# A change to a kernel

A Trainium2 kernel in raw Bass. Each change is traced through the code before it is run; then its result is given, and at the end why.

## The inputs

From the reference program:

~~~python
kernel_name = 'mk_adaln_ffn_d2_seqx_r8_7a10b1'
~~~

The reference program's inputs, by name, type and shape:

~~~text
x: float32 [128, 32, 128]
cond_8: float32 [128, 8]
L0_cond_W_base: float32 [128, 128]
L0_cond_b_base: float32 [128]
L0_cond_As: float32 [8, 16, 128]
L0_cond_Bs: float32 [8, 128, 16]
L0_ffn_weight: float32 [128, 128]
L0_ffn_gamma: float32 [128]
L0_ffn_beta: float32 [128]
L1_cond_skill_gate: float32 [8, 128, 512]
L1_cond_skill_up: float32 [8, 128, 512]
L1_cond_skill_down: float32 [8, 512, 128]
L1_cond_shared_gate: float32 [128, 512]
L1_cond_shared_up: float32 [128, 512]
L1_cond_shared_down: float32 [512, 128]
L1_ffn_w_gate: float32 [384, 128]
L1_ffn_w_up: float32 [384, 128]
L1_ffn_w_down: float32 [128, 384]
~~~

## The kernel

This version passes the check below. Parts that the changes do not touch are left out, as marked.

~~~python
from contextlib import ExitStack
import concourse.bass as bass
from concourse import mybir
F32 = mybir.dt.float32
F32R = mybir.dt.float32r
BF16 = mybir.dt.bfloat16
I32 = mybir.dt.int32
I16 = mybir.dt.int16
U16 = mybir.dt.uint16
U32 = mybir.dt.uint32
ALU = mybir.AluOpType
ACT = mybir.ActivationFunctionType
X = mybir.AxisListType.X
ADD, SUB, MUL = ALU.add, ALU.subtract, ALU.mult
T = 32
E = 8
SL = 8
NT = 39
NSLOT = SL * NT
XR = 4
RM = 12582912.0
J0 = 2
EARLY = J0 + 3
class Queue:
    def __init__(self, sem):
        self.sem, self.n, self.items = sem, 0, []
    def do(self, fn, *waits, sig=True):
        self.n += bool(sig)
        self.items.append((waits, fn, self.sem if sig else None, 1))
        return (self.sem, self.n)
    def dma(self, fn, sem, count, *waits):
        self.items.append((waits, fn, sem, 16))
        return (sem, 16 * count)
    def wait(self, *waits):
        self.items.append((waits, None, None, 0))
    def emit(self, eng):
        seen = {}
        for waits, fn, sem, by in self.items:
            for s, v in waits:
                if v > seen.get(s.name, 0):
                    eng.wait_ge(s, v)
                    seen[s.name] = v
            if fn is not None:
                ins = fn(eng)
                if sem is not None:
                    ins.then_inc(sem, by)
def program(nc, x, cond, Wb, bb, As, Bs, fw, gamma, beta, sg, su, sd, hg, hu, hd, wg, wu, wd, out):
    ctx = ExitStack()
    with ctx:
        base = 16512
        off = [base]
        def at(name, shape, dt, o=None):
            n = 2 if dt in (BF16, I16, U16) else 4
            for d in shape[1:]:
                n *= d
            n = (n + 31) // 32 * 32
            if o is None:
                o = off[0]
                off[0] += n
            assert o + n <= 229344, (name, o + n)
            return nc.alloc_sbuf_tensor_at(name, shape, dt, offset=o)
        def sem(name):
            return ctx.enter_context(nc.semaphore(name))
        ps = ctx.enter_context(nc.psum_tensor("ps", [128, 4096], F32))
# ... lines 65 to 67 left out
        WQ = at("WQ", [128, 9, 128], F32)
        S = at("S", [128, 192], F32)
        S4 = at("S4", [128, 48], F32)
        etI = at("etI", [1, 2, 40], I32)
        ordI = at("ordI", [1, NSLOT], I32)
        sidx = at("sidx", [128, 8], U32)
        R1 = off[0]
        WD = at("WD", [128, 2, E * 512], F32R)
        Wr = at("Wr", [128, 3, 2, 2, 512], F32R)
        RX = off[0]
        XT = at("XT", [128, 2, T, 128], F32R)
        C = at("C", [128, T, 128], F32)
        RH = off[0]
        Gb = at("Gb", [128, 2, 512], F32)
        HbS = at("HbS", [128, 4, 512], F32)
        Hh = at("Hh", [128, 4, 512], F32R)
        Hl = at("Hl", [128, 4, 512], F32R)
        RQ = off[0]
        xg = at("xg", [128, XR, 2, SL * T], F32R)
        Yb = at("Yb", [128, 4, 2, 128], F32)
        off[0] = RQ + 24576
        tern = at("tern", [128, 128], BF16)
        SHh = [at(f"SHh{m}", [128, 512], F32R) for m in range(2)]
        SHl = [at(f"SHl{m}", [128, 512], F32R) for m in range(2)]
        SD = at("SD", [128, 2, 512], F32R)
# ... lines 93 to 119 left out
        etF = at("etF", [1, 40], F32)
        ST = at("ST", [128, 2, 8], F32)
        KC = at("KC", [128, 8], F32)
# ... lines 123 to 129 left out
        BT = at("BT", [128, 128], F32)
# ... lines 131 to 141 left out
        U = at("U", [128, 3, 4096], F32, R1 + 49152)
        G = at("G", [128, 3, 4096], F32, RH)
        tS = at("tS", [128, 4, 1024], F32, R1)
        U_i = at("U_i", [128, 3, 4096], I16, R1)
        UA = at("UA", [128, 12, 1024], I16, R1 + 16384)
# ... lines 147 to 151 left out
        wscr = nc.dram_tensor("wscr", (E * 128, 2048), F32, kind="Internal").ap()
        yscr = nc.dram_tensor("yscr", (SL * NT, 4096), F32, kind="Internal").ap()
        pe, act, dve, pool, sp = (Queue(sem(n)) for n in ("s_pe", "s_act", "s_dve", "s_pool", "s_sp"))
        def tr(o_, i_, id_):
            return lambda e: e.transpose(o_, i_, id_)
        def mm(o_, l, r, start, stop):
            return lambda e: e.matmul(o_, l, r, start=start, stop=stop, skip_group_check=True)
        def cp(o_, i_):
            return lambda e: e.tensor_copy(o_, i_)
        def acp(o_, i_, func=ACT.Copy, **kw):
            return lambda e: e.activation(o_, i_, func, **kw)
        def tt(o_, a, b, op):
            return lambda e: e.tensor_tensor(o_, a, b, op)
        def ts(o_, a, s1, s2, op0, op1=ALU.bypass):
            return lambda e: e.tensor_scalar(o_, a, s1, s2, op0, op1)
        def stt(o_, a, s, b, op0, op1):
            return lambda e: e.scalar_tensor_tensor(out=o_, in0=a, scalar=s, in1=b, op0=op0, op1=op1)
        def red(o_, i_, op, absv=False):
            return lambda e: e.tensor_reduce(o_, i_, X, op, apply_absolute_value=absv)
        def split(src, hi, lo, *waits, free=()):
            a = act.do(acp(hi, src), *waits, *free)
            return a, dve.do(tt(lo, src, hi.bitcast(F32), SUB), a, *waits, *free)
        s_in = [sem(f"s_in{i}") for i in range(8)]
        s_wst = [sem(f"s_wst{i}") for i in range(4)]
# ... lines 176 to 178 left out
        NG = 2 * E
        NR = NG + 3
        def load_w(n):
# ... lines 182 to 192 left out
            else:
                l_stg[n] = sp.dma(lambda e: e.dma_start(dst, src), s_wd[n - NR], 1)
        def opt(d, k):
            return (d[k],) if k in d else ()
        d_rm = dve.do(lambda e: e.memset(S4[:, 36:37], RM))
        d_one = dve.do(lambda e: e.memset(S4[0:1, 40:41], 1.0))
        RMC = S4[:, 36:37]
# ... lines 200 to 204 left out
        for a_, b_ in ((0, 4), (4, 8), (8, 16), (16, 24), (24, 32)):
# ... lines 206 to 218 left out
        k_bc = pool.do(lambda e: e.iota(bcI[:, :], pattern=[[0, 1]], base=0, channel_multiplier=1))
        k0 = pool.do(lambda e: e.memset(tri[:, :], 1.0))
        k_id = pool.do(lambda e: e.affine_select(out=identF[:, :], in_=identF[:, :], compare_op=ALU.not_equal, fill=1.0,
                                                 base=0, pattern=[[-1, 128]], channel_multiplier=1), k0)
        k_tri = pool.do(lambda e: e.affine_select(out=tri[:, :], in_=tri[:, :], compare_op=ALU.is_gt, fill=0.0,
                                                  base=0, pattern=[[1, 128]], channel_multiplier=-1), k0)
        k_ctr = pool.do(ts(ctr[:, :], identF[:, :], 1.0, -1.0 / 128, MUL, ADD), k_id)
        k_kc = pool.do(lambda e: e.memset(KC[:, 0:4], -0.5))
        k_kd = pool.do(lambda e: e.memset(KC[:, 4:5], 1.0 / 128))
        nw, nd = 0, NR
        w_out = {}
        def split_w(count):
            nonlocal nw, nd
            for n in range(nw, min(nw + count, NR)):
                b = n % 8
                if n < NG:
                    hi, lo, free = wst[:, n % 4, 0, :], wst[:, n % 4, 1, :], opt(w_out, n - 4)
                else:
                    m = n - NG
                    hi, lo, free = (SHh[m][:, :], SHl[m][:, :], ()) if m < 2 else (SD[:, 0, :], SD[:, 1, :], ())
                a = act.do(acp(hi, stg[:, b, :]), l_stg[n], *free)
                stg_free[n] = pool.do(tt(lo, stg[:, b, :], hi.bitcast(F32), SUB), a)
                if n < NG:
                    w_out[n] = sp.dma(lambda e, n=n: e.dma_start(
                        wscr[128 * (n // 2):128 * (n // 2) + 128, 1024 * (n % 2):1024 * (n % 2) + 1024],
                        wst[:, n % 4, :, :].bitcast(F32).rearrange("p a h -> p (a h)")), s_wst[n % 4], n // 4 + 1, stg_free[n])
# ... lines 245 to 250 left out
        def split_d(e_):
            ws = slice(512 * e_, 512 * e_ + 512)
            hi, lo = WD[:, 0, ws], WD[:, 1, ws]
            a = act.do(acp(hi, wdr[:, e_, :]), l_stg[NR + e_])
            return pool.do(tt(lo, wdr[:, e_, :], hi.bitcast(F32), SUB), a)
        tok = {}
        def route():
# ... lines 258 to 261 left out
            p_ = pe.do(tr(bank[6][:, 384:512], w2r[:, :], identF[:, :]), a, k_id)
            tok["w2"] = dve.do(cp(w2T[:, :], bank[6][:, 384:512]), p_)
            d_ = dve.do(lambda e: e.reciprocal(S[:, 14:15], S[:, 13:14]), c_e)
            d_ = dve.do(ts(S[:, 16:24], S[:, 16:24], S[:, 14:15], None, MUL), d_)
            a = dve.do(cp(iof[:, :], ioi[:, :]), k_io8)
            d_ = dve.do(lambda e: e.max(S[:, 24:32], S[:, 16:24]), d_)
            yield
            d_i = dve.do(lambda e: e.max_index(sidx[:, :], S[:, 24:32], S[:, 16:24]), d_)
            d_ = dve.do(tt(S[:, 32:33], S[:, 24:25], S[:, 25:26], ADD), d_)
            dve.do(cp(S[:, 40:42], sidx[:, 0:2]), d_i)
            d_ = dve.do(lambda e: e.reciprocal(S[:, 33:34], S[:, 32:33]), d_)
            d2 = (dve.sem, dve.n - 1)
            dve.do(ts(S[:, 48:56], iof[:, 0:8], S[:, 40:41], None, ALU.is_equal), d2)
            d_ = dve.do(ts(S[:, 34:36], S[:, 24:26], S[:, 33:34], None, MUL), d_)
# ... lines 276 to 279 left out
            yield True
            pe.do(mm(bank[6][:, 0:8], tri[:, :], S[:, 64:72], True, True), d4, k_tri, sig=False)
            p_ = pe.do(mm(bank[6][:, 8:16], ones[:, :], S[:, 64:72], True, True))
            yield True
            dve.do(cp(S[:, 72:80], bank[6][:, 0:8]), p_)
            d_ = dve.do(ts(S[:, 80:88], bank[6][:, 8:16], 1.0 / SL, 0.5 - 0.5 / SL, MUL, ADD), p_)
            yield
            d_f = dve.do(red(S[:, 10:11], fwr[:, :], ADD, True), l_fw)
            d_ = dve.do(ts(S[:, 80:88], S[:, 80:88], RM, RM, ADD, SUB), d_)
            yield
            d_ = dve.do(cp(S[:, 88:96], S[:, 80:88]), d_)
            yield
            for i in range(1, E):
                d_ = dve.do(tt(S[:, 88 + i:89 + i], S[:, 87 + i:88 + i], S[:, 88 + i:89 + i], ADD), d_)
                yield
            d_ = dve.do(tt(S[:, 96:104], S[:, 88:96], S[:, 80:88], SUB), d_)
            d5 = dve.do(ts(etF[:, 0:NT], iof[0:1, 0:NT], S[0:1, 88:89], None, ALU.is_ge))
            yield
            d_ = dve.do(stt(S[:, 96:104], S[:, 96:104], float(SL), S[:, 72:80], MUL, ADD), d_)
            yield True
            p_f = pe.do(mm(bank[6][:, 16:17], ones[:, :], S[:, 10:11], True, True), d_f)
            for i in range(1, E - 1):
                yield
                d5 = dve.do(stt(etF[:, 0:NT], iof[0:1, 0:NT], S[0:1, 88 + i:89 + i], etF[:, 0:NT], ALU.is_ge, ADD), d5)
                if i < 3:
                    k = 48 if i == 1 else 56
                    d_ = dve.do(tt(S[:, k:k + 8], S[:, k:k + 8], S[:, 96:104], MUL), d_)
                if i == 3:
                    d_ = dve.do(red(S[:, 42:44].rearrange("p (k a) -> p k a", a=1),
                                    S[:, 48:64].rearrange("p (k e) -> p k e", k=2), ADD), d_)
                if i == 4:
                    for p in range(4):
                        tok["sidx"] = dve.do(ts(sidx[:, 2 * p:2 * p + 2], S[:, 42:44], 4.0, float(p), MUL, ADD), d_)
            yield
            dve.do(ts(tmpP[:, :], iof[:, :], S[:, 42:43], None, ALU.is_equal), d_)
            dve.do(ts(etI[:, 0, 0:NT], etF[:, 0:NT], 512.0, None, MUL), d5)
            tok["et"] = dve.do(ts(etI[:, 1, 0:NT], etF[:, 0:NT], 128.0, None, MUL), d5)
            yield True
            dve.do(cp(bcF[:, :], bcI[:, :]), k_bc)
            d_P = dve.do(stt(Pm[:, :], iof[:, :], S[:, 43:44], tmpP[:, :], ALU.is_equal, ADD), (dve.sem, dve.n - 1))
            yield
            d_ = dve.do(ts(S[:, 44:45], bank[6][:, 16:17], 0.7 / 16384, None, MUL), p_f)
            yield
            d6 = dve.do(ts(S[:, 45:46], S[:, 44:45], -1.0, None, MUL), d_)
            dve.do(ts(tpos[:, :], fwr[:, :], S[:, 44:45], None, ALU.is_gt), d_)
            yield
            d_ = dve.do(ts(tneg[:, :], fwr[:, :], S[:, 45:46], None, ALU.is_lt), d6)
            yield True
            p_ = pe.do(mm(bank[6][0:1, 0:NSLOT], bcF[:, :], Pm[:, :], True, True), d_P)
            d7 = dve.do(tt(tsc[:, :], tpos[:, :], tneg[:, :], ADD), d_)
            d_ = dve.do(tt(tpos[:, :], tpos[:, :], tneg[:, :], SUB), d_)
            yield
            d7 = dve.do(red(S[:, 46:47], tsc[:, :], ADD), d7)
# ... lines 333 to 336 left out
            yield True
            tok["ord"] = dve.do(cp(ordI[:, :], bank[6][0:1, 0:NSLOT]), p_)
            yield True
            pe.do(mm(bank[6][:, 18:20], ones[:, :], S[:, 46:48], True, True), d_, tok["ord"], sig=False)
            p_ = pe.do(tr(bank[6][:, 384:512], tpos[:, :], identF[:, :]), tok["w2"])
            yield True
            d_ = dve.do(ts(S[:, 140:141], bank[6][:, 18:19], 1.0, None, ALU.max), p_)
            tok["tern"] = dve.do(cp(tern[:, :], bank[6][:, 384:512]), p_)
            yield
            d_ = dve.do(lambda e: e.reciprocal(S[:, 141:142], S[:, 140:141]), d_)
# ... lines 347 to 350 left out
        def fill(k=1):
            nonlocal held
            for _ in range(k):
                if not held:
                    held = bool(next(routing, True))
# ... lines 356 to 360 left out
        def cols(j):
            return slice(512 * j, 512 * j + 512)
        def hidden(i):
            if 0 <= i < 8:
                b = i % 3
                pe.do(mm(A1, AsTh[:, :], xTh[:, b, :], True, False), a_xh[i], d_ws[1], *opt(d_hs, i - 1), sig=False)
                pe.do(mm(A1, AsTl[:, :], xTh[:, b, :], False, False), sig=False)
                p_h[i] = pe.do(mm(A1, AsTh[:, :], xTl[:, b, :], False, True), d_xl[i])
                d_hs[i] = dve.do(tt(hs[:, i % 2, :].rearrange("p (t b) -> p t b", t=4), A1.rearrange("p (t b) -> p t b", t=4),
                                    w2T[:, :].rearrange("p (a b) -> p a b", a=1).broadcast_to([128, 4, 128]), MUL),
                                 p_h[i], tok["w2"], *opt(p_z, i - 2))
        def rows():
            for k in range(3):
                p_ = pe.do(mm(AZ[:, k:k + 1], grow[0:1, k, :], S4[0:1, 40:41], True, True), l_gb, d_one, sig=(k == 2))
            d_ = dve.do(cp(S[:, 8:10], AZ[:, 0:2]), p_)
            d_bb = dve.do(cp(S[:, 143:144], AZ[:, 2:3]), p_)
            p_ = pe.do(mm(AV[:, 0:128], bsr[:, :], ctr[:, :], True, True), l_bs)
            tok["bt"] = act.do(acp(BT[:, :], AV[:, 0:128]), p_)
            p_ = pe.do(mm(AZ[:, 8:9], ctr[:, :], S[:, 143:144], True, True), d_bb)
            tok["bc"] = act.do(acp(KC[:, 5:6], AZ[:, 8:9]), p_)
            tok["gb"] = dve.do(tt(KC[:, 6:7], KC[:, 5:6], S[:, 8:9], MUL), tok["bc"])
        def norm_in(i):
            if 0 <= i < 8:
                b = i % 3
                pe.do(mm(AZ, WbTh[:, :], xTh[:, b, :], True, False), a_ws[0], tok["bc"], *opt(a_zg, i - 1), sig=False)
                pe.do(mm(AZ, WbTl[:, :], xTh[:, b, :], False, False), d_ws[0], sig=False)
                pe.do(mm(AZ, WbTh[:, :], xTl[:, b, :], False, False), sig=False)
                p_z[i] = pe.do(mm(AZ, BT[:, :], hs[:, i % 2, :], False, True), tok["bt"], d_hs[i])
                a_sq[i] = act.do(acp(sq[:, i % 2, :], AZ, ACT.Square, bias=KC[:, 5:6]), p_z[i], *opt(p_v, i - 2))
                a_zg[i] = act.do(acp(xnT[:, cols(i)], AZ, ACT.Identity, scale=S[:, 8:9], bias=KC[:, 6:7]), p_z[i], tok["gb"])
        SPLITS = (0, 2, 2, 3, 3, 2, 2, 2, 0, 3, 0, 0)
        for n in range(12):
# ... lines 393 to 430 left out
            if 0 <= i < 8:
                B = AR[i % 2]
# ... lines 433 to 446 left out
        a_wm = (act.sem, act.n)
        d_w01, d_sidx, d_ord, d_et = tok["w01"], tok["sidx"], tok["ord"], tok["et"]
        d_ = dve.do(red(S[:, 180:181], S[:, 184:192], ALU.max), *d_red.values())
        def turn_max(src, B, d_):
            return pe.do(tr(B[0:1, 0:128], src, identF[:, :]), d_)
        def top_max(B, k, p_):
            return dve.do(red(S4[0:1, 41 + k:42 + k], B[0:1, 0:128], ALU.max), p_)
        def spread_max(B, k, d_):
            return pe.do(mm(B[:, 128:129], S4[0:1, 40:41].broadcast_to([1, 128]), S4[0:1, 41 + k:42 + k], True, True), d_, d_one)
        def keep_warm(k, B, w_, x_, *waits):
            for _ in range(k):
                pe.do(mm(B, w_, x_, True, True), *waits, sig=False)
        def allmax(src, B, k, d_, *busy):
            def warm(i):
                if busy:
                    keep_warm(busy[0][i], *busy[1:])
            warm(0)
            p_ = turn_max(src, B, d_)
            warm(1)
            p_ = spread_max(B, k, top_max(B, k, p_))
            warm(2)
            return p_
        k_ = allmax(S[:, 180:181], bank[6], 0, d_, (12, 1, 7), bank[2], WbTh[:, :], xTh[:, 0, :])
        d_ = dve.do(ts(S[:, 182:183], bank[6][:, 128:129], 1e-8, 1.0 / 127, ALU.max, MUL), k_)
        dve.do(lambda e: e.reciprocal(S[:, 183:184], S[:, 182:183]), d_)
        d_sa = dve.do(tt(S[:, 180:181], S[:, 182:183], S[:, 142:143], MUL), d_)
        a_q, p_q, d_q, d_qt = {}, {}, {}, {}
        lastA = (pe.sem, pe.n), (act.sem, act.n)
        fP = {}
        def quant(j):
            c = slice(512 * j, 512 * j + 512)
            a_q[j] = act.do(acp(xnT[:, c], xnT[:, c], ACT.Identity, scale=S[:, 183:184], bias=RMC), d_sa, d_rm)
            d_qt[j] = dve.do(ts(qT[:, c], xnT[:, c], RM, None, SUB), a_q[j], *lastA)
        def product(j):
            c = slice(512 * j, 512 * j + 512)
            for t in range(4):
                p_ = pe.do(mm(bank[5 + j % 3][:, 128 * t:128 * t + 128], qT[:, c][:, 128 * t:128 * t + 128], tern[:, :],
                              True, True), d_qt[j], *opt(fP, j - 3), sig=(t == 3))
            p_q[j] = p_
        def add_x(j):
            xj = X1w[:, 512 * j:512 * j + 512]
            d_q[j] = dve.do(stt(xj, bank[5 + j % 3], S[:, 180:181], xj, MUL, ADD), p_q[j])
        d_xt = []
        def turn_x(j):
            B = bank[5 + j % 3]
            for t in range(4):
                p_ = pe.do(tr(B[:, 128 * t:128 * t + 128], X1[:, 4 * j + t, :], identF[:, :]),
                           d_q[j], sig=(t == 3))
            hi, lo = (XT[:, a, 4 * j:4 * j + 4, :].rearrange("p t b -> p (t b)") for a in range(2))
            a = act.do(acp(hi, B), p_, *lastA, k_wm, d_ord)
            d_ = dve.do(tt(lo, B, hi.bitcast(F32), SUB), a)
            fP[j] = d_
            d_xt.append(d_)
        BG, BU, BY, BX = (bank[0], bank[1]), (bank[2], bank[3]), (bank[4], bank[5]), (bank[6], bank[7])
        fG, fU, fY, fX = [lastA, lastA], [lastA, lastA], [lastA, lastA], [(), ()]
        HK = 4 * J0
        d_hb, p_up, a_up, p_dn, h_lo, d_y, k_g, d_k = {}, {}, {}, {}, {}, {}, {}, {}
        d_c, a_k = [], {}
        free1 = (*lastA, k_wm, d_ord, *w_out.values())
        def place(n):
            return (n if n < HK else n + 2) % 4
        def shared_up(n, *free):
            j, q, b = n // 4, n % 4, n % 2
            xh, xl = (XT[:, a, 4 * j:4 * j + 4, :].rearrange("p t b -> p (t b)") for a in range(2))
            ws = slice(128 * q, 128 * q + 128)
            for m, B in ((0, BG[b]), (1, BU[b])):
                pe.do(mm(B, SHh[m][:, ws], xh, True, False), d_xt[j], k_wm, a_wm, *(fG[b], fU[b])[m], sig=False)
                pe.do(mm(B, SHl[m][:, ws], xh, False, False), sig=False)
                p_up[n] = pe.do(mm(B, SHh[m][:, ws], xl, False, True))
                if m == 0:
                    a_up[n] = act.do(acp(Gb[:, b, :], B, ACT.Gelu_apprx_tanh), p_up[n], *opt(d_hb, n - 2), *free)
                    fG[b] = (a_up[n],)
        def shared_hidden(n, *free):
            d_hb[n] = dve.do(tt(HbS[:, place(n), :], Gb[:, n % 2, :], BU[n % 2], MUL), p_up[n], a_up[n], *opt(h_lo, n - 4), *free)
            fU[n % 2] = (d_hb[n],)
        def shared_split(n, eng, *free):
            a = act.do(acp(Hh[:, place(n), :], HbS[:, place(n), :]), d_hb[n], *opt(p_dn, n - 4), *free)
            h_lo[n] = eng.do(tt(Hl[:, place(n), :], HbS[:, place(n), :], Hh[:, place(n), :].bitcast(F32), SUB), a)
        def flat(A, j, a=0, b=4):
            return A[:, 4 * j + a:4 * j + b, :].rearrange("p t c -> p (t c)")
        def shared_down(m):
            j, q = m // 4, m % 4
            k = 0 if j < J0 else j % 2
            B, ws = BY[k], slice(128 * q, 128 * q + 128)
            hi, lo = Hh[:, place(m), :], Hl[:, place(m), :]
            pe.do(mm(B, SD[:, 0, ws], hi, q == 0, False), h_lo[m], *fY[k], sig=False)
            pe.do(mm(B, SD[:, 1, ws], hi, False, False), sig=False)
            p_ = p_dn[m] = pe.do(mm(B, SD[:, 0, ws], lo, False, q == 3))
            if q == 3:
                if j < EARLY:
                    d_y[j] = act.do(acp(flat(C, j), B), p_, *(free1 if j < J0 else ()))
                else:
                    d_y[j] = dve.do(tt(flat(C, j), B, flat(C, j), ADD), p_, a_k[j])
                fY[k] = (d_y[j],)
        reg, regw = {}, {}
        def expert_of(i):
            def ld(e):
                reg[i] = e.value_load(etI[0:1, 0, i:i + 1], min_val=0, max_val=7 * 512)
            pe.items.append(((d_et,), ld, None, 0))
        s_wr = [sem(f"s_wr{k}") for k in range(3)]
        l_wr, p_unit = {}, {}
        def load_tile(i):
            def ld(e):
                regw[i] = e.value_load(etI[0:1, 1, i:i + 1], min_val=0, max_val=7 * 128)
            sp.items.append(((d_et,), ld, None, 0))
            l_wr[i] = sp.dma(lambda e: e.dma_start(
                Wr[:, i % 3, :, :, :].bitcast(F32).rearrange("p m a h -> p (m a h)"), wscr[bass.ds(regw[i], 128), :]),
                s_wr[i % 3], i // 3 + 1, *(w_out.values() if i == 2 else ()), *((k_wd,) if i == 0 else ()), *opt(p_unit, i - 3))
        expert_of(0)
        def shared_first(n):
            if n < HK:
                shared_up(n, *free1)
                shared_hidden(n, *free1)
            if 1 <= n <= HK:
                shared_split(n - 1, pool if n - 1 < 4 else dve, *free1)
            if 2 <= n < HK + 2:
                shared_down(n - 2)
        for j in range(11):
            if j < 8:
                quant(j)
            if 1 <= j < 9:
                product(j - 1)
            if 2 <= j < 10:
                add_x(j - 2)
            if 3 <= j:
                turn_x(j - 3)
            if 3 <= j:
                k_wd = split_d(j - 3)
            if 4 <= j:
                shared_first(j - 4)
        for n in range(7, HK + 2):
            shared_first(n)
        part1 = [a_q[7], p_q[7], d_xt[7]]
        for i in (2, 0, 1):
            load_tile(i)
        def four_bits():
            Sb = S4[:, 0:36]
            w9 = WQ[:, :, :].rearrange("p k (q i) -> p (k q) i", i=32)
            def wide(c):
                return c.rearrange("p (q a) -> p q a", a=1).broadcast_to([128, 36, 32])
            d_ = dve.do(lambda e: e.tensor_reduce(Sb, w9, X, ALU.max, apply_absolute_value=True), l_r9)
            yield
            d_ = dve.do(ts(Sb, Sb, 1.0 / 7.0, 1e-12, MUL, ALU.max), d_)
            yield
            d_ = dve.do(lambda e: e.reciprocal(S[:, 104:140], Sb), d_)
            yield
            d_ = dve.do(tt(w9, w9, wide(S[:, 104:140]), MUL), d_)
            yield
            d_ = dve.do(ts(WQ[:, :, :], WQ[:, :, :], RM, RM, ADD, SUB), d_)
            yield
            tok["wq"] = dve.do(tt(w9, w9, wide(Sb), MUL), d_)
        bits = four_bits()
        last_of = {n % 4: n for n in range(HK)}
        fH = [tuple(p_dn[last_of[2 * b + u]] for u in range(2)) for b in range(2)]
        fHb = [(h_lo[last_of[u]],) for u in range(2)]
        fGb = [(d_hb[HK - 2 + u],) for u in range(2)]
        fYb = [(), (), (), ()]
        fY[1] = (d_xt[7],)
        fX = [(d_xt[7],), (d_xt[7],)]
        first = tuple(part1)
        regb, k_xg = {}, {}
        def fetch(i):
            def ld(e):
                regb[i] = nc.values_load_multi_w_load_instructions(
                    ordI[0:1, SL * i:SL * i + SL], engines=(mybir.EngineType.Pool,), min_val=0, max_val=127)[1]
            pool.items.append(((d_ord,), ld, None, 0))
            for s in range(SL):
                k_xg[i] = pool.do(lambda e, s=s: e.tensor_copy(
                    xg[:, i % XR, :, T * s:T * s + T], XT[:, :, :, bass.ds(regb[i][s], 1)].rearrange("p a t o -> p a (t o)")),
                    *first, *opt(p_unit, i - XR), sig=(s == SL - 1))
        d_h, h_split = {}, {}
        def unit(i, u):
            xh, xl = (xg[:, i % XR, a, :] for a in range(2))
            pe.wait(k_xg[i], l_wr[i], k_wd, *fG[u], *fU[u])
            for m, B in ((0, BG[u]), (1, BU[u])):
                for q in range(2):
                    cs = slice(256 * u + 128 * q, 256 * u + 128 * q + 128)
                    o_ = B[:, 256 * q:256 * q + 256]
                    wh, wl = (Wr[:, i % 3, m, a, cs] for a in range(2))
                    pe.do(mm(o_, wh, xh, True, False), sig=False)
                    pe.do(mm(o_, wl, xh, False, False), sig=False)
                    p_ = pe.do(mm(o_, wh, xl, False, True), sig=(q == 1))
                if m == 0:
                    a = act.do(acp(Gb[:, u, :], B, ACT.Gelu_apprx_tanh), p_, *(opt(d_h, (i - 1, u)) or fGb[u]))
                    fG[u] = (a,)
            d_h[i, u] = dve.do(tt(HbS[:, u, :], Gb[:, u, :], BU[u], MUL), p_, a, *(opt(h_split, (i - 1, u)) or fHb[u]))
            fU[u] = (d_h[i, u],)
            p_unit[i] = p_
        def split_h(i):
            b = i % 2
            for u in range(2):
                hi, lo = (A[:, 2 * b + u, :] for A in (Hh, Hl))
                a = act.do(acp(hi, HbS[:, u, :]), d_h[i, u], *fH[b])
                h_split[i, u] = dve.do(tt(lo, HbS[:, u, :], hi.bitcast(F32), SUB), a)
        s_y = [sem(f"s_y{k}") for k in range(4)]
        y_tok = [None] * 4
        def half(q, h):
            return slice(256 * (q % 2) + 128 * h, 256 * (q % 2) + 128 * h + 128)
        def down(i):
            b, r = i % 2, i % 4
            for h in range(2):
                Z = BY[b][:, 256 * h:256 * h + 256]
                out_ = Z.rearrange("p (a n) -> p a n", a=2)
                for q in range(4):
                    pe.do(lambda e, q=q, h=h, out_=out_: e.matmul(out_, Hh[:, 2 * b + q // 2, half(q, h)], WD[:, :, bass.ds(reg[i] + 128 * q, 128)],
                                                                    start=(q == 0), stop=False, skip_group_check=True),
                          h_split[i, q // 2], *fY[b], sig=False)
                    p_ = pe.do(lambda e, q=q, h=h, Z=Z: e.matmul(Z[:, 0:128], Hl[:, 2 * b + q // 2, half(q, h)], WD[:, 0, bass.ds(reg[i] + 128 * q, 128)],
                                                                   start=False, stop=(q == 3), skip_group_check=True),
                               sig=(q == 3 and h == 1))
            fH[b] = (p_,)
            return p_
        def sum_y(i, p_):
            b, r = i % 2, i % 4
            for h in range(2):
                d_ = dve.do(red(Yb[:, r, h, :].rearrange("p (n a) -> p n a", a=1),
                                BY[b][:, 256 * h:256 * h + 256].rearrange("p (a n) -> p n a", a=2), ADD), p_, *fYb[r])
            y_tok[r] = sp.dma(lambda e, i=i, r=r: e.dma_start(
                yscr[SL * i:SL * i + SL, :].rearrange("(r s) (t h) -> (s t) r h", r=2, t=T), Yb[:, r, :, :]), s_y[r], i // 4 + 1, d_)
            fYb[r] = (y_tok[r],)
            fY[b] = (d_,)
        p_down = {}
        for i in range(XR):
            fetch(i)
        for i in range(NT + 1):
            if i >= 2:
                sum_y(i - 2, p_down[i - 2])
            if i < NT:
                if i:
                    expert_of(i)
                unit(i, 0)
                unit(i, 1)
                split_h(i)
                if i + 3 < NT:
                    load_tile(i + 3)
                if i + XR < NT:
                    fetch(i + XR)
            else:
                for n in range(HK, HK + 2):
                    shared_up(n, d_h[NT - 1, n % 2])
                    shared_hidden(n)
                shared_split(HK, dve, p_down[NT - 2])
            if i >= 4:
                next(bits, None)
            if i >= 1:
                p_down[i - 1] = down(i - 1)
        sum_y(NT - 1, p_down[NT - 1])
        moe_done = ((pe.sem, pe.n), (dve.sem, dve.n), (act.sem, act.n))
        l_g = {}
        pool.wait(*y_tok, d_sidx, *moe_done)
        for p in (2, 3, 0, 1):
            s_g = sem(f"s_g{p}")
            for k, D in enumerate((G0, G1)):
                l_g[p] = pool.dma(lambda e, k=k, D=D, p=p: e.indirect_dma_start(
                    out=D[:, 8 * p:8 * p + 8, :].rearrange("p t c -> p (t c)"), out_offset=None,
                    in_=yscr.rearrange("n (q c) -> (n q) c", q=4),
                    in_offset=bass.IndirectOffsetOnAxis(ap=sidx[:, 2 * p + k:2 * p + k + 1], axis=0)), s_g, k + 1)
        def weigh(j):
            k_g[j] = act.do(acp(flat(G0, j), flat(G0, j), ACT.Identity, scale=S[:, 38:39]), l_g[j // 2], d_w01)
            d_k[j] = dve.do(stt(flat(G0, j), flat(G1, j), S[:, 39:40], flat(G0, j), MUL, ADD), k_g[j])
        def turn_k(j):
            nonlocal fK
            for t in range(4):
                p_ = pe.do(tr(BX[1][:, 128 * t:128 * t + 128], G0[:, 4 * j + t, :], identF[:, :]), d_k[j], *fK, sig=(t == 3))
            if j < EARLY:
                d_y[j] = dve.do(tt(flat(C, j), BX[1], flat(C, j), ADD), p_, d_y[j])
                fK = (d_y[j],)
            else:
                a_k[j] = act.do(acp(flat(C, j), BX[1]), p_)
                fK = (a_k[j],)
        def largest_c(j):
            d_c.append(dve.do(red(S[:, 184 + j:185 + j], flat(C, j), ALU.max, True), d_y[j]))
        fK = fX[1]
        def turn_wf(g_):
            nonlocal d_wf
            for q in range(3):
                p_ = pe.do(tr(BX[0][:, 128 * q:128 * q + 128], WQ[:, 3 * g_ + q, :], identF[:, :]), *fX[0], *opt(a_wf, g_ - 1),
                           *((d_wf,) if d_wf else ()), tok["wq"], sig=(q == 2))
            src = BX[0][:, 0:384]
            if g_ == 2:
                a_wf[g_] = act.do(acp(WFd[:, :, :].rearrange("p k c -> p (k c)"), src), p_)
                return
            h_ = WFh[:, 3 * g_:3 * g_ + 3, :].rearrange("p k c -> p (k c)")
            l_ = WFl[:, 3 * g_:3 * g_ + 3, :].rearrange("p k c -> p (k c)")
            a_wf[g_], d_wf = split(src, h_, l_, p_)
        a_wf, d_wf = {}, None
        weighs = {16: 5, 18: 6, 20: 7, 22: 0, 24: 1, 25: 2, 27: 3, 28: 4}
        turns = {n + 2: j for n, j in weighs.items()}
        largest = {25: (0,), 26: (5,), 27: (1,), 28: (2,), 30: (3,), 32: (6, 4)}
        for n in range(HK, 34):
            if HK + 2 <= n < 32:
                shared_up(n)
                shared_hidden(n, *moe_done)
            if HK + 1 < n <= 32:
                shared_split(n - 1, dve if n < 17 or n > 30 else pool, *(moe_done if n - 1 >= HK + 2 else (p_down[NT - 2],)))
            if n >= HK + 2:
                shared_down(n - 2)
            if n in turns:
                turn_k(turns[n])
            if n in (11, 12, 13):
                turn_wf(n - 11)
            if n in weighs:
                weigh(weighs[n])
            if n in largest:
                for j in largest[n]:
                    largest_c(j)
        largest_c(7)
        end2 = [(pe.sem, pe.n), (act.sem, act.n), (dve.sem, dve.n), (pool.sem, pool.n)]
        act.do(acp(S[:, 11:12], S[:, 13:14], ACT.Sigmoid))
        SX, IX, SU, IU, SG_, IG, SGQ, S2, I2, S3, I3, SXQ, SGR, TMP, MXC, MXG, MXU, MX2, MX3, RC = range(44, 64)
        GM, UM, G2M, OM = 66, 78, 90, 104
        def col(k):
            return S[:, k:k + 1]
        def slot(s):
            return ps[:, 1024 * s:1024 * s + 1024]
        def sloti(s):
            return slot(s).bitcast(I32)
        Uf = U[:, :, :].rearrange("p k n -> p (k n)")
        Gf = G[:, :, :].rearrange("p k n -> p (k n)")
        def pc(p):
            return slice(1024 * p, 1024 * p + 1024)
        d_ = dve.do(red(col(TMP), S[:, 184:192], ALU.max), *d_c)
        k_ = allmax(col(TMP), bank[7], 1, d_, (7, 1, 8), bank[0], SHh[0][:, 0:128], XT[:, 0, 0:4, :].rearrange("p t b -> p (t b)"))
        d_ = dve.do(ts(col(SX), bank[7][:, 128:129], 1.0 / 32767, 1e-12, MUL, ALU.max), k_)
        d_ix = dve.do(lambda e: e.reciprocal(col(IX), col(SX)), d_)
        d_sxq = dve.do(ts(col(SXQ), col(SX), 1.0 / 32767, None, MUL), d_)
        xch, xcl = {}, {}
        def quant_c(j):
            cs = slice(512 * j, 512 * j + 512)
            hi = XCh[:, cs].bitcast(F32)
            if j % 2:
                c_ = pool.do(ts(C_i[:, cs], flat(C, j), col(IX), 0.0, MUL, ADD), d_ix, *end2)
            else:
                c_ = act.do(acp(C_i[:, cs], flat(C, j), ACT.Identity, scale=col(IX)), d_ix, *end2)
            if j == 0:
                xch[j] = act.do(acp(XCh[:, cs], C_i[:, cs]), c_)
            else:
                xch[j] = pool.do(ts(XCh[:, cs], C_i[:, cs], 1.0, 0.0, MUL, ADD), c_, *end2)
            if j in (3, 5, 7):
                k_ = pool.do(ts(flat(C, j), C_i[:, cs], 1.0, 0.0, MUL, ADD), c_)
                xcl[j] = pool.do(tt(XCl[:, cs], flat(C, j), hi, SUB), xch[j], k_)
            else:
                xcl[j] = dve.do(tt(XCl[:, cs], C_i[:, cs], hi, SUB), xch[j], *end2)
        fs = {s: (*end2, d_sxq) for s in range(4)}
        g_red, u_red = {}, {}
        def piece(q, jp):
            return 4 * q + jp
        def products(w_, q, jp, s):
            wh, wl = WFh[:, 3 * w_ + q, :], WFl[:, 3 * w_ + q, :]
            for h in range(2):
                j, B = 2 * jp + h, bank[2 * s + h]
                cs = slice(512 * j, 512 * j + 512)
                pe.do(mm(B, wh, XCh[:, cs], True, False), xch[j], d_wf, *fs[s], sig=False)
                pe.do(mm(B, wl, XCh[:, cs], False, False), sig=False)
                p_ = pe.do(mm(B, wh, XCl[:, cs], False, True), xcl[j])
            return p_
        def unit(q, jp, s):
            p_, p = products(1, q, jp, s), piece(q, jp)
            a = act.do(acp(Gf[:, pc(p)], slot(s)), p_, *end2)
            fs[s] = (a,)
            return p, a
        def largest_of(D, p, m, tok_):
            return dve.do(red(S[:, m + p:m + p + 1], D[:, pc(p)], ALU.max, True), tok_)
        def scale_of(sc, iv, mx, p_):
            d_ = dve.do(ts(col(sc), mx, col(SXQ), 1e-12, MUL, ALU.max), p_, d_sxq)
            d_ = dve.do(lambda e: e.reciprocal(col(iv), col(sc)), d_)
            return dve.do(tt(col(iv), col(iv), col(SX), MUL), d_)
# ... lines 814 to 824 left out
        HALF = {"a": slice(0, 512), "b": slice(512, 1024)}
# ... lines 826 to 829 left out
        slots, of = [2, 3], {}
        def up_unit(k):
            p_u[k] = products(0, *order[k], k % 2)
        def up_out(k):
            p = piece(*order[k])
            a_u[k] = act.do(acp(Uf[:, pc(p)], slot(k % 2)), p_u[k], *end2)
            fs[k % 2] = (a_u[k],)
            if k == 11:
                slots.append(1)
        def up_max(k):
            p = piece(*order[k])
            u_red[p] = largest_of(Uf, p, UM, a_u[k])
        def gate_q(p):
            of[p] = slots.pop(0)
            a_g[p] = act.do(acp(sloti(of[p]), Gf[:, pc(p)], ACT.Identity, scale=col(IG)), tk["ig"], *fs[of[p]])
        def gate_s(p, h=""):
            c = HALF.get(h, slice(0, 1024))
            a_s[p, h] = act.do(acp(tS[:, p % 4, c], sloti(of[p])[:, c], ACT.Sigmoid, scale=col(SG_)), a_g[p], *opt(k_t, (p - 4, "")))
        def gate_t(p, h=""):
            c = HALF.get(h, slice(0, 1024))
            k_t[p, h] = pool.do(ts(t_i[:, p % 4, c], tS[:, p % 4, c], 65536.0, 0.0, MUL, ADD), a_s[p, h], *opt(d_y2, (p - 4, "")))
        def gate_y(p, h=""):
            c = HALF.get(h, slice(0, 1024))
            d_y2[p, h] = dve.do(tt(Gf[:, pc(p)][:, c], sloti(of[p])[:, c], t_i[:, p % 4, c], MUL), k_t[p, h], a_g[p])
            if h != "a":
                slots.append(of[p])
                fs[of[p]] = (d_y2[p, h],)
        def gate_max(p, h=""):
            m = G2M + p + (h == "b")
            tk["y"] = dve.do(red(S[:, m:m + 1], Gf[:, pc(p)][:, HALF.get(h, slice(0, 1024))], ALU.max, True), d_y2[p, h])
        def u_abs(p):
            a_abs[p] = act.do(acp(UA[:, p, :], Uf[:, pc(p)], ACT.Abs, scale=col(IU)), tk["iu"], p_u[11])
        def u_q(p):
            k_u[p] = pool.do(ts(U_if[:, pc(p)], Uf[:, pc(p)], col(IU), 0.0, MUL, ADD), tk["iu"], *k_t.values(), *opt(o_, p - 8))
        def prod_q(p):
            a_f[p] = act.do(acp(sloti(p % 3), Gf[:, pc(p)], ACT.Abs, scale=col(I2)), d_i2, *fs[p % 3])
        def prod_max(p):
            o_[p] = dve.do(lambda e: e.tensor_tensor_reduce(
                out=unread[:, p % 2, :], in0=sloti(p % 3), in1=UA[:, p, :], scale=1.0, scalar=0.0, op0=MUL, op1=ALU.max,
                accum_out=S[:, OM + p:OM + p + 1]), a_f[p], a_abs[p], *opt(o_, p - 2))
            fs[p % 3] = (o_[p],)
        def gate_turn():
            pe.wait(*fs[3])
            tk["p"] = turn_max(col(MXG), bank[7], d_gm)
        def gate_top():
            tk["p"] = top_max(bank[7], 2, tk["p"])
        def gate_spread():
            tk["p"] = spread_max(bank[7], 2, tk["p"])
        def gate_scale():
            tk["ig"] = scale_of(SG_, IG, bank[7][:, 128:129], tk["p"])
            d_ = dve.do(ts(col(SGQ), col(SG_), 1.0 / 65536, None, MUL), tk["ig"])
            tk["sgr"] = dve.do(ts(col(SGR), col(SGQ), 1.0 / 32767, None, MUL), d_)
        def up_red():
            tk["u"] = dve.do(red(col(MXU), S[:, UM:UM + 12], ALU.max), *u_red.values())
        def up_turn():
            pe.wait(*fs[0])
            tk["u"] = turn_max(col(MXU), bank[1], tk["u"])
        def up_top():
            tk["u"] = top_max(bank[1], 3, tk["u"])
        def up_spread():
            tk["u"] = spread_max(bank[1], 3, tk["u"])
        def up_scale():
            tk["iu"] = scale_of(SU, IU, bank[1][:, 128:129], tk["u"])
            fs[0] = (tk["iu"],)
            slots.append(0)
# ... lines 895 to 898 left out
        def run(text):
            for k in text.split():
                if k in alone:
                    alone[k]()
                elif k[-1] in "ab":
                    steps[k[0]](int(k[1:-1]), k[-1])
                else:
                    steps[k[0]](int(k[1:]))
# ... lines 907 to 911 left out
        d_ = dve.do(red(col(MX2), S[:, G2M:G2M + 13], ALU.max), tk["y"])
        p_ = allmax(col(MX2), bank[7], 4, d_)
        d_s2 = dve.do(ts(col(S2), bank[7][:, 128:129], col(SGR), 1e-12, MUL, ALU.max), p_, tk["sgr"])
        d_ = dve.do(lambda e: e.reciprocal(col(I2), col(S2)), d_s2)
# ... lines 916 to 923 left out
        d_ = dve.do(red(col(MX3), S[:, OM:OM + 12], ALU.max), o_[11])
        p_ = allmax(col(MX3), bank[7], 5, d_, (0, 0, 8), *wx)
        d_ = dve.do(ts(col(S3), bank[7][:, 128:129], col(SGR), 1e-12, MUL, ALU.max), p_, d_i3)
        d_ = dve.do(lambda e: e.reciprocal(col(RC), col(S3)), d_)
# ... lines 928 to 930 left out
        def home(j, t):
            return bank[0 if (j, t // 2) == (7, 1) else j]
        d_st, o_p, used = {}, {}, {}
        PARTS = {0: (0, 1, 2, 3, 4), 1: (0, 2, 4)}
        def signed(j):
            if j < 8:
                used[j] = act.do(acp(Qs[:, j % 2, :, :], G[:, :, 512 * j:512 * j + 512], ACT.Identity, scale=col(I2)), d_i2, *opt(d_st, j - 2))
# ... lines 938 to 951 left out
        def down_o(j):
            for t in range(4):
                c1 = slice(512 * j + 128 * t, 512 * j + 128 * t + 128)
                for q in range(3):
                    p_o[j, t] = pe.do(mm(home(j, t)[:, 128 * t:128 * t + 128], G[:, q, c1], WFd[:, q, :], q == 0, q == 2),
                                      o_p[j, t], a_wf[2], *((d_o[0],) if j == 7 else ()), sig=(q == 2 and t % 2))
        def add_o(j):
            w = 2 if j == 7 else 4
            for t in range(0, 4, w):
                cs = slice(512 * j + 128 * t, 512 * j + 128 * (t + w))
                z = home(j, t)[:, 128 * t:128 * (t + w)]
                d_o[j] = dve.do(stt(X1w[:, cs], z, col(S3), X1w[:, cs], MUL, ADD), p_o[j, t + w - 1])
                l_o[j] = sp.dma(lambda e, cs=cs, t=t, w=w: e.dma_start(
                    out[:, 4 * j + t:4 * j + t + w, :].rearrange("p t c -> p (t c)"), X1w[:, cs]),
                    s_ob[j % 4], j // 4 + 1 + (t > 0), d_o[j])
        for n in range(10):
# ... lines 968 to 971 left out
            if n >= 2:
                add_o(n - 2)
        sp.wait(*(l_o[j] for j in range(4, 8)))
        block = ctx.enter_context(nc.Block())
        @block.sync
        def _(e):
            sp.emit(e)
        @block.gpsimd
        def _(e):
            pool.emit(e)
        @block.scalar
        def _(e):
            act.emit(e)
        @block.vector
        def _(e):
            dve.emit(e)
        @block.tensor
        def _(e):
            pe.emit(e)
_INS = ['x', 'cond_8', 'L0_cond_W_base', 'L0_cond_b_base', 'L0_cond_As', 'L0_cond_Bs', 'L0_ffn_weight', 'L0_ffn_gamma',
        'L0_ffn_beta', 'L1_cond_skill_gate', 'L1_cond_skill_up', 'L1_cond_skill_down', 'L1_cond_shared_gate',
        'L1_cond_shared_up', 'L1_cond_shared_down', 'L1_ffn_w_gate', 'L1_ffn_w_up', 'L1_ffn_w_down']
def kernel(**inputs):
# ... lines 995 to 1000 left out
    for name in _INS:
        a = _np.ascontiguousarray(inputs[name])
        arrays[f"in_{name}_dram"] = a
        args.append(nc.dram_tensor(f"in_{name}_dram", a.shape, _mybir.dt.from_np(a.dtype), kind="ExternalInput").ap())
    args.append(nc.dram_tensor("out_0_dram", (128, 32, 128), _mybir.dt.float32, kind="ExternalOutput").ap())
# ... lines 1006 to 1009 left out
~~~

## The check

Each version is built for the chip and then run in the instruction-level simulator with its race detector on. The run must end, and the outputs must be finite and agree with the reference within bounds. A version can fail by a data race, a semaphore race, a deadlock, NaN or inf, wrong values, a read of memory that it has not written, or a refusal by the build. The simulator fills memory that was never written with NaN and refuses most reads of bytes that still belong to an earlier tile.

## Change 1, to the kernel above

~~~diff
--- before.py
+++ after.py
@@ -16,6 +16,7 @@
 E = 8
 SL = 8
 NT = 39
+NM = 36
 NSLOT = SL * NT
 XR = 4
 RM = 12582912.0
@@ -33,9 +34,17 @@
         return (sem, 16 * count)
     def wait(self, *waits):
         self.items.append((waits, None, None, 0))
-    def emit(self, eng):
-        seen = {}
+    def over(self, load, limit, inner, *waits):
+        box = {}
+        self.items.append((waits, lambda e: box.update(v=load(e)), None, 0))
+        return lambda: self.items.append((box, limit, inner, None))
+    def emit(self, eng, seen=()):
+        seen = dict(seen)
         for waits, fn, sem, by in self.items:
+            if by is None:
+                with eng.If(waits["v"] > fn):
+                    sem.emit(eng, seen)
+                continue
             for s, v in waits:
                 if v > seen.get(s.name, 0):
                     eng.wait_ge(s, v)
@@ -292,7 +301,9 @@
             for i in range(1, E):
                 d_ = dve.do(tt(S[:, 88 + i:89 + i], S[:, 87 + i:88 + i], S[:, 88 + i:89 + i], ADD), d_)
                 yield
+            d_cum = d_
             d_ = dve.do(tt(S[:, 96:104], S[:, 88:96], S[:, 80:88], SUB), d_)
+            dve.do(cp(etF[0:1, NT:NT + 1], S[0:1, 95:96]), d_cum)
             d5 = dve.do(ts(etF[:, 0:NT], iof[0:1, 0:NT], S[0:1, 88:89], None, ALU.is_ge))
             yield
             d_ = dve.do(stt(S[:, 96:104], S[:, 96:104], float(SL), S[:, 72:80], MUL, ADD), d_)
@@ -312,7 +323,7 @@
                         tok["sidx"] = dve.do(ts(sidx[:, 2 * p:2 * p + 2], S[:, 42:44], 4.0, float(p), MUL, ADD), d_)
             yield
             dve.do(ts(tmpP[:, :], iof[:, :], S[:, 42:43], None, ALU.is_equal), d_)
-            dve.do(ts(etI[:, 0, 0:NT], etF[:, 0:NT], 512.0, None, MUL), d5)
+            dve.do(ts(etI[:, 0, 0:NT + 1], etF[:, 0:NT + 1], 512.0, None, MUL), d5)
             tok["et"] = dve.do(ts(etI[:, 1, 0:NT], etF[:, 0:NT], 128.0, None, MUL), d5)
             yield True
             dve.do(cp(bcF[:, :], bcI[:, :]), k_bc)
@@ -520,15 +531,15 @@
             d_hb[n] = dve.do(tt(HbS[:, place(n), :], Gb[:, n % 2, :], BU[n % 2], MUL), p_up[n], a_up[n], *opt(h_lo, n - 4), *free)
             fU[n % 2] = (d_hb[n],)
         def shared_split(n, eng, *free):
-            a = act.do(acp(Hh[:, place(n), :], HbS[:, place(n), :]), d_hb[n], *opt(p_dn, n - 4), *free)
-            h_lo[n] = eng.do(tt(Hl[:, place(n), :], HbS[:, place(n), :], Hh[:, place(n), :].bitcast(F32), SUB), a)
+            a = act.do(acp(Hh[:, n % 4, :], HbS[:, place(n), :]), d_hb[n], *opt(p_dn, n - 4), *free)
+            h_lo[n] = eng.do(tt(Hl[:, n % 4, :], HbS[:, place(n), :], Hh[:, n % 4, :].bitcast(F32), SUB), a)
         def flat(A, j, a=0, b=4):
             return A[:, 4 * j + a:4 * j + b, :].rearrange("p t c -> p (t c)")
         def shared_down(m):
             j, q = m // 4, m % 4
             k = 0 if j < J0 else j % 2
             B, ws = BY[k], slice(128 * q, 128 * q + 128)
-            hi, lo = Hh[:, place(m), :], Hl[:, place(m), :]
+            hi, lo = Hh[:, m % 4, :], Hl[:, m % 4, :]
             pe.do(mm(B, SD[:, 0, ws], hi, q == 0, False), h_lo[m], *fY[k], sig=False)
             pe.do(mm(B, SD[:, 1, ws], hi, False, False), sig=False)
             p_ = p_dn[m] = pe.do(mm(B, SD[:, 0, ws], lo, False, q == 3))
@@ -551,7 +562,7 @@
             sp.items.append(((d_et,), ld, None, 0))
             l_wr[i] = sp.dma(lambda e: e.dma_start(
                 Wr[:, i % 3, :, :, :].bitcast(F32).rearrange("p m a h -> p (m a h)"), wscr[bass.ds(regw[i], 128), :]),
-                s_wr[i % 3], i // 3 + 1, *(w_out.values() if i == 2 else ()), *((k_wd,) if i == 0 else ()), *opt(p_unit, i - 3))
+                *((s_wr[i % 3], i // 3 + 1) if i < NM else (s_wz[i - NM], 1)), *(w_out.values() if i == 2 else ()), *((k_wd,) if i == 0 else ()), *opt(p_unit, i - 3))
         expert_of(0)
         def shared_first(n):
             if n < HK:
@@ -579,6 +590,8 @@
         part1 = [a_q[7], p_q[7], d_xt[7]]
         for i in (2, 0, 1):
             load_tile(i)
+        l_fill = sp.dma(lambda e: e.dma_start(yscr[SL * NM:SL * NT, :], XT[0:SL * (NT - NM), 0, :, :].bitcast(F32).rearrange("p t b -> p (t b)")),
+                        sem("s_fill"), 1, *d_xt)
         def four_bits():
             Sb = S4[:, 0:36]
             w9 = WQ[:, :, :].rearrange("p k (q i) -> p (k q) i", i=32)
@@ -632,18 +645,22 @@
             d_h[i, u] = dve.do(tt(HbS[:, u, :], Gb[:, u, :], BU[u], MUL), p_, a, *(opt(h_split, (i - 1, u)) or fHb[u]))
             fU[u] = (d_h[i, u],)
             p_unit[i] = p_
+        def pair(i):
+            return i % 2 if i < NM else 1
         def split_h(i):
-            b = i % 2
+            b = pair(i)
             for u in range(2):
                 hi, lo = (A[:, 2 * b + u, :] for A in (Hh, Hl))
                 a = act.do(acp(hi, HbS[:, u, :]), d_h[i, u], *fH[b])
                 h_split[i, u] = dve.do(tt(lo, HbS[:, u, :], hi.bitcast(F32), SUB), a)
         s_y = [sem(f"s_y{k}") for k in range(4)]
+        s_z = [sem(f"s_z{k}") for k in range(NT - NM)]
+        s_wz = [sem(f"s_wz{k}") for k in range(NT - NM)]
         y_tok = [None] * 4
         def half(q, h):
             return slice(256 * (q % 2) + 128 * h, 256 * (q % 2) + 128 * h + 128)
         def down(i):
-            b, r = i % 2, i % 4
+            b, r = pair(i), i % 4
             for h in range(2):
                 Z = BY[b][:, 256 * h:256 * h + 256]
                 out_ = Z.rearrange("p (a n) -> p a n", a=2)
@@ -657,43 +674,71 @@
             fH[b] = (p_,)
             return p_
         def sum_y(i, p_):
-            b, r = i % 2, i % 4
+            b, r = pair(i), i % 4
             for h in range(2):
                 d_ = dve.do(red(Yb[:, r, h, :].rearrange("p (n a) -> p n a", a=1),
                                 BY[b][:, 256 * h:256 * h + 256].rearrange("p (a n) -> p n a", a=2), ADD), p_, *fYb[r])
             y_tok[r] = sp.dma(lambda e, i=i, r=r: e.dma_start(
-                yscr[SL * i:SL * i + SL, :].rearrange("(r s) (t h) -> (s t) r h", r=2, t=T), Yb[:, r, :, :]), s_y[r], i // 4 + 1, d_)
+                yscr[SL * i:SL * i + SL, :].rearrange("(r s) (t h) -> (s t) r h", r=2, t=T), Yb[:, r, :, :]), *((s_y[r], i // 4 + 1) if i < NM else (s_z[i - NM], 1)), d_)
             fYb[r] = (y_tok[r],)
             fY[b] = (d_,)
         p_down = {}
         for i in range(XR):
             fetch(i)
-        for i in range(NT + 1):
+        inner = [Queue(sem(n)) for n in ("s_pe2", "s_act2", "s_dve2", "s_pool2", "s_sp2")]
+        outer = (pe, act, dve, pool, sp)
+        def tiles(e):
+            return e.value_load(etI[0:1, 0, NT:NT + 1], min_val=0, max_val=NT * 512)
+        branch = [q.over(tiles, NM * 512, r, d_et) for q, r in zip(outer, inner)]
+        for i in range(NM + 1):
             if i >= 2:
                 sum_y(i - 2, p_down[i - 2])
-            if i < NT:
+            if i < NM:
                 if i:
                     expert_of(i)
                 unit(i, 0)
                 unit(i, 1)
                 split_h(i)
-                if i + 3 < NT:
+                if i + 3 < NM:
                     load_tile(i + 3)
-                if i + XR < NT:
+                if i + XR < NM:
                     fetch(i + XR)
             else:
                 for n in range(HK, HK + 2):
-                    shared_up(n, d_h[NT - 1, n % 2])
+                    shared_up(n, d_h[NM - 1, n % 2])
                     shared_hidden(n)
-                shared_split(HK, dve, p_down[NT - 2])
+                shared_split(HK, dve, p_down[NM - 2])
             if i >= 4:
                 next(bits, None)
             if i >= 1:
                 p_down[i - 1] = down(i - 1)
-        sum_y(NT - 1, p_down[NT - 1])
+        sum_y(NM - 1, p_down[NM - 1])
+        kept = [list(a_) for a_ in (fG, fU, fY, fH, fYb, y_tok)]
+        for b_ in branch:
+            b_()
+        pe, act, dve, pool, sp = inner
+        sp.wait(l_fill)
+        for i in range(NM, NT):
+            fetch(i)
+            load_tile(i)
+            expert_of(i)
+            for u in range(2):
+                if i == NM:
+                    dve.wait(h_lo[HK], *(d_hb[HK + v] for v in range(2)))
+                    act.wait(h_lo[HK], *(d_hb[HK + v] for v in range(2)))
+                unit(i, u)
+            split_h(i)
+            p_down[i] = down(i)
+            sum_y(i, p_down[i])
+        ended = [(q.sem, q.n) for q in inner[:4]] + [y_tok[i % 4] for i in range(NM, NT)]
+        for q in inner:
+            q.wait(*ended)
+        pe, act, dve, pool, sp = outer
+        for a_, k_ in zip((fG, fU, fY, fH, fYb, y_tok), kept):
+            a_[:] = k_
         moe_done = ((pe.sem, pe.n), (dve.sem, dve.n), (act.sem, act.n))
         l_g = {}
-        pool.wait(*y_tok, d_sidx, *moe_done)
+        pool.wait(*y_tok, l_fill, d_sidx, *moe_done)
         for p in (2, 3, 0, 1):
             s_g = sem(f"s_g{p}")
             for k, D in enumerate((G0, G1)):
@@ -738,7 +783,7 @@
                 shared_up(n)
                 shared_hidden(n, *moe_done)
             if HK + 1 < n <= 32:
-                shared_split(n - 1, dve if n < 17 or n > 30 else pool, *(moe_done if n - 1 >= HK + 2 else (p_down[NT - 2],)))
+                shared_split(n - 1, dve if n < 17 or n > 30 else pool, *(moe_done if n - 1 >= HK + 2 else (p_down[NM - 2],)))
             if n >= HK + 2:
                 shared_down(n - 2)
             if n in turns:
~~~

### Trace

1. Hunks in order.
 - `NM = 36`; `Queue.over` and a recursive `emit` with `eng.If`.
 - Route: a new `cp` into `etF[0:1, 39:40]` from `S[0:1, 95:96]`; the `etI` row 0 write widens from 39 to 40 columns.
 - `shared_split`/`shared_down`: Hh/Hl slot `place(n)` becomes `n % 4`; HbS keeps `place(n)`.
 - `load_tile`: semaphores `s_wz[i-36]` for i >= 36.
 - `l_fill`: DMA of XT, 24 partitions, into yscr rows 288..311.
 - `pair(i)`: 1 for i >= 36, touching Hh/Hl 2,3 and bank 5. `s_z` serves late y stores.
 - Main loop to 36; tiles 36..38 go to five inner queues under a branch; lists are saved and restored; gathers also wait on `l_fill`; `p_down[NT - 2]` becomes `p_down[NM - 2]`.

2. Count value. The loop `for i in range(1, E)` ends by writing `S[:, 95:96]`, whose token is `d_cum`. The `cp` waits for it. S[95] is then the sum over eight experts of ceil(count/8): count 0 gives 0.4375, rounding to 0; count 1 gives 0.5625, rounding to 1. With 256 slots the maximum is 39. `etF` is `[1, 40]` and `etI` is `[1, 2, 40]`, so column 39 exists. The widened `ts` waits on the final `d5`, a later value of the same DVE semaphore than the `cp`, and each DVE op signals in FIFO order. 37*512 = 18944 > 18432 takes the branch, 36*512 does not. `max_val` 19968 covers 39.

3. Reading the count. `over` adds an item with waits `(d_et,)`; `d_et` is the `ts` after the row 0 write, so all five loads are ordered. `box.update` returns None and the semaphore is None, so no `then_inc` is called. The branch item is (box, 18432, inner, None): `by is None` reads `waits["v"]`, `fn` and `sem` accordingly. All five engines read the same word, so all decide alike. `seen = dict(seen)` copies, so inner waits cannot suppress later outer ones. `dict(())` is empty for the first call.

4. Could any outer wait target an inner increment when the branch is skipped? After the branch, fG, fU, fY, fH, fYb and y_tok are restored by slice assignment, and the queue names point to `outer`. The dictionaries d_h, h_split, p_unit, k_xg and p_down keep inner tokens for 36..38. Later printed readers use only `p_down[NM - 2]` = 34, recorded on an outer queue. `moe_done` is taken from the restored outer queues. No skipped increment is awaited.

5. Names used early. `load_tile` mentions `s_wz` before its definition, but the calls for 2, 0, 1 and 3..35 take the `i < NM` arm. `s_wz` exists before load 36. Counts on `s_wr` reach 35//3+1 = 12 per slot and on `s_y` 35//4+1 = 9; each remains consecutive. New semaphores total 5+3+3+1 = 12, against the 256 on the core, of which some are reserved.

6. Hh slots. Through n = 7, `place(n)` equals n modulo 4, so nothing changes. `shared_split(8)` at i = 36 writes Hh/Hl[0]; the previous reader is down(34), pair 0, slots 0 and 1. The wait is `p_down[34]`, set in trip i = 35 and issued on PE before `shared_up(8)`: no cycle. Down(35) reads slots 2 and 3, untouched. Split 9, at n = 10, writes slot 1 under the same wait. Split 10 writes slot 2 with `moe_done`, covering down(35). Split 12 writes slot 0 after `p_dn[8]`. `shared_down` reads `m % 4`, matching the writer.

7. Does the branch damage the shared state in flight? Alive at entry are Hh/Hl[0] (split 8) and HbS[3] (hidden 9). Inner tiles write HbS[0,1], Hh/Hl[2,3], bank 5 and Gb[0,1]. Gb was last read by hidden 8 and 9; the inner ACT queue waits on `d_hb[8]` and `d_hb[9]`. Banks 0..3: the inner PE wait has fG = `a_up[8]`, `a_up[9]` and fU = `d_hb[8]`, `d_hb[9]`. Nothing live is overwritten.

8. Tile 36 by hand.
 - xg slot 0: Pool waits `p_unit[32]`.
 - Wr slot 0: SP waits `p_unit[33]`; its load signals `s_wz[0]` to 16, and the unit waits for it.
 - Gelu into Gb[0] waits `d_h[35,0]`; HbS[0] waits `h_split[35,0]`.
 - Hh[2] waits fH[1], which is `p_down[35]`; Hl[2] follows through ACT.
 - Bank 5 waits fY[1], from sum_y(35), issued before the branch.
 - Yb slot 0 waits the store of tile 32.
 Tile 37 uses Wr 1 after `p_unit[34]`, xg 1, Yb 1; its Hh[2,3] write waits inner p_down[36] and bank 5 waits sum_y(36). Tile 38 is alike, with slots 2 and `p_unit[35]`.

9. Inner SP order is fill wait, load 36, y36, load 37, y37, load 38, y38. Load 37 needs only outer work, and y36 needs load 36 only. Every engine drains through its outer items, none of which need inner ones. No cycle is present. Register names `reg[i]`, `regw[i]` and `regb[i]` are loaded inside the same branch that uses them.

10. Exit. `ended` holds the final counts of PE, ACT, DVE and Pool plus three y stores; every inner queue waits on all. The last PE matmul of `down` signals, as do the last `red` ops. Thus work after the branch is ordered behind it even with restored tokens. Weight loads are complete because PE waited for them.

11. `l_fill` waits all of `d_xt`; each is a DVE op behind the ACT write of the hi half, so XT is written. The shapes are 24 by 4096 on both sides. The inner `sp.wait(l_fill)` orders the y stores over the same rows, needed because two DMAs on one queue are not ordered (Trainium skill, DMA: Bandwidth & Descriptors). The gather waits on `l_fill`, so no unwritten row is read. XT stays in use by `shared_up(31)`, well after that wait.

12. Trip counts. `next(bits, None)` runs for i = 4..36, 33 times for a six-stage generator. sum_y covers 0..35, with 34 in the last trip and 35 after it. All tiles are accounted for.

13. No ordering, slot or count fault follows. The riskiest new access is the inner tiles' use of Gb, banks 0..3 and Hh/Hl around shared steps 8 and 9; `pair(i)` returning 1, the `n % 4` slots, the inner PE wait on fG and fU and `act.wait(h_lo[HK], ...)` close it. What remains is whether a branch with register loads on ACT and DVE builds; the Trainium skill does not say. `route`, partly left out, could hold another user of `etF` column 39. The forecast is a pass.

Verdict before the run: it passes the check (chance of passing: 80 in 100).

### Result

The version passed the check. It also gave the right result on a Trainium2 chip.

## Why change 1 passed

A near version failed with a semaphore race:

~~~text
SemaphoreRace: The program ends on core 0 but no engine of the core is ordered after these semaphore increments. Wait for each on core 0 before the program ends (a plain Pool drain also waits for Pool's own DMAs):
  semaphore $141 s_fill: SP (I-268) (incremented it to 16)
~~~

From that version to this one:

~~~diff
--- before.py
+++ after.py
@@ -739,5 +739,5 @@
         moe_done = ((pe.sem, pe.n), (dve.sem, dve.n), (act.sem, act.n))
         l_g = {}
-        pool.wait(*y_tok, d_sidx, *moe_done)
+        pool.wait(*y_tok, l_fill, d_sidx, *moe_done)
         for p in (2, 3, 0, 1):
             s_g = sem(f"s_g{p}")
~~~

The easiest place to break was the fill store `l_fill`. It is issued on the outer SP queue, but `sp.wait(l_fill)` sits on the inner SP queue, which is emitted only under `eng.If(waits["v"] > fn)`. With a tile count of 36 or less the branch is skipped, that wait never executes, and the final outer `sp.wait(*(l_o[j] for j in range(4, 8)))` does not name `s_fill`. The line that keeps it right is the unconditional `pool.wait(*y_tok, l_fill, d_sidx, *moe_done)`.

The near version lacks only `l_fill` in that call. Its message says no engine is ordered after `s_fill` reached 16, so the run most likely skipped the branch. The deciding rule comes from the message: some engine of the core must be ordered after each DMA's semaphore increment before the program ends, as by a wait (a plain Pool drain also waits for Pool's own DMAs). The same wait also orders the fill before the gathers from `yscr`. The Trainium skill, "DMA: Bandwidth & Descriptors", states that only the full increment of 16 means the data has landed.

When the branch is taken, the inner wait orders the fill before the stores of tiles 36 to 38 over the same rows 288 to 311. Restoring `kept` leaves no printed outer wait that depends on an inner increment. The near version was not run on a chip.

The trace in hindsight. The forecast was right. Steps 4 and 7 to 10 carried the branch: restored lists, live slots and banks, no cycle, and a joint exit wait. Step 11 quoted the deciding wait, but only as protection for the gather. It did not say that `sp.wait(l_fill)` vanishes when the branch is skipped, so that the Pool wait is then the only one on `s_fill` before the program ends; the skipped case was tested in step 4 only for waits that could never be met. The result settles step 13's doubt whether the branch and its register loads build. Its remark on another user of `etF` column 39 rested on left-out lines of `route`; the correct values show no harm in this run.

To carry over. When a change issues a DMA outside a runtime branch and waits for it inside, check that an unconditional wait on its semaphore remains on the path where the branch is skipped, both for later readers and for the end of the program.
